# A change to a kernel

A Trainium2 kernel in raw Bass. Each change is traced through the code before it is run; then its result is given, and at the end why.

## The inputs

From the reference program:

~~~python
kernel_name = 'mk_seq_postln_d2_jaxref_r4_04b8f1'
~~~

The reference program's inputs, by name, type and shape:

~~~text
L0_attn_hidden_states: float32 [1, 2048, 512]
L0_attn_Wq: float32 [512, 512]
L0_attn_Wk: float32 [512, 512]
L0_attn_Wv: float32 [512, 512]
L0_attn_Wo: float32 [512, 512]
L0_attn_bank_weights: float32 [16, 4]
L0_attn_memories: float32 [4, 16, 32, 32]
L0_attn_memory_norms: float32 [4, 16, 32]
L0_ffn_wa: float32 [512, 16]
L0_ffn_rg: float32 [16, 512, 256]
L0_ffn_rgb: float32 [16, 256]
L0_ffn_rw1: float32 [16, 512, 256]
L0_ffn_rb1: float32 [16, 256]
L0_ffn_rw2: float32 [16, 256, 512]
L0_ffn_rb2: float32 [16, 512]
L0_ffn_sg: float32 [2, 512, 256]
L0_ffn_sgb: float32 [2, 256]
L0_ffn_sw1: float32 [2, 512, 256]
L0_ffn_sb1: float32 [2, 256]
L0_ffn_sw2: float32 [2, 256, 512]
L0_ffn_sb2: float32 [2, 512]
L1_attn_qw: float32 [512, 512]
L1_attn_qb: float32 [512]
L1_attn_kw: float32 [512, 512]
L1_attn_kb: float32 [512]
L1_attn_vw: float32 [512, 512]
L1_attn_vb: float32 [512]
L1_attn_fw1: float32 [32, 64]
L1_attn_fb1: float32 [64]
L1_attn_fw2: float32 [64, 64]
L1_attn_fb2: float32 [64]
L1_attn_ow: float32 [512, 512]
L1_attn_ob: float32 [512]
L1_ffn_gate_w: float32 [512, 64]
L1_ffn_bias: float32 [64]
L1_ffn_w_gate: float32 [64, 512, 192]
L1_ffn_w_up: float32 [64, 512, 192]
L1_ffn_w_down: float32 [64, 192, 512]
L1_ffn_ws_gate: float32 [512, 192]
L1_ffn_ws_up: float32 [512, 192]
L1_ffn_ws_down: float32 [192, 512]
~~~

## The kernel

This version passes the check below. Parts that the changes do not touch are left out, as marked.

~~~python
from contextlib import ExitStack
import numpy as np
import concourse.bass as bass
import concourse.mybir as mybir
F32 = mybir.dt.float32
F32R = mybir.dt.float32r
BF16 = mybir.dt.bfloat16
I32 = mybir.dt.int32
U32 = mybir.dt.uint32
ALU = mybir.AluOpType
ACT = mybir.ActivationFunctionType
AX = mybir.AxisListType
P = 128
# ... lines 14 to 17 left out
CH = 512
# ... lines 19 to 27 left out
        self.bank = [ctx.enter_context(nc.psum_tensor(f"bank{i}", [P, 512], F32)) for i in range(8)]
    def sem(self, name):
        self.sems.append(self.nc.alloc_semaphore(name=name))
        return self.sems[-1]
# ... lines 32 to 35 left out
    def sb(self, name, shape, dt=F32, ctx=None):
        return (ctx or self.ctx).enter_context(self.nc.sbuf_tensor(name, shape, dt))
def mm3(pe, out, a_hi, a_lo, b_hi, b_lo, start, stop):
    pe.matmul(out, a_hi, b_hi, start=start, stop=False)
    pe.matmul(out, a_hi, b_lo, start=False, stop=False)
    return pe.matmul(out, a_lo, b_hi, start=False, stop=stop)
# ... lines 42 to 66 left out
def ln_apply(k, vec, tile):
    return vec.tensor_scalar(k.x[:, tile, :], k.x[:, tile, :], k.mv[:, tile, 0:1], k.rstd[:, tile:tile + 1],
                             ALU.subtract, ALU.mult)
def attention0(k):
    nc, bank, io = k.nc, k.bank, k.io
    NB, G, HG, DH = 4, 4, 4, 32
    with ExitStack() as ctx:
        sb = lambda name, shape, dt=F32: k.sb("a0_" + name, shape, dt, ctx)
# ... lines 75 to 107 left out
        s_m, s_rn, s_comb = k.sem("a0_reads"), k.sem("a0_reads_weighted"), k.sem("a0_combined")
# ... lines 109 to 147 left out
        with nc.Block() as block:
# ... lines 149 to 190 left out
            def _(pe):
# ... lines 192 to 202 left out
                def query(c, m):
# ... lines 204 to 212 left out
                    for b in range(KD):
                        mm = mm3(pe, bank[2 + u % 2][:, :], wq_hi[:, b, m * P:(m + 1) * P], wq_lo[:, b, m * P:(m + 1) * P],
# ... lines 215 to 232 left out
                def read(v):
# ... lines 234 to 237 left out
                    mm3(pe, bank[4 + v % 2][:, :], sg_hi[:, s, g, tok], sg_lo[:, s, g, tok],
                        mem_hi[:, g, :], mem_lo[:, g, :], True, True).then_inc(s_m, 1)
# ... lines 240 to 245 left out
                def project(i):
# ... lines 247 to 251 left out
                    for b in range(KD):
                        mm = mm3(pe, bank[6][:, :], ct_hi[:, i % 2, b, :], ct_lo[:, i % 2, b, :],
# ... lines 254 to 257 left out
            def _(act):
# ... lines 259 to 269 left out
                def turned_hi(n, dst):
                    act.wait_ge(s_tps, n + 1)
                    act.activation(dst, bank[n % 2][:, :], ACT.Copy).then_inc(s_thi, 1)
# ... lines 273 to 294 left out
            def _(vec):
                def bank_weights():
# ... lines 297 to 303 left out
                    vec.tensor_tensor(by_n(bw), by_n(bw), over(bmax), ALU.subtract).then_inc(s_bsub, 1)
# ... lines 305 to 308 left out
                    vec.reciprocal(bsum[:, :, :], bsum[:, :, :]).then_inc(s_c, 1)
# ... lines 310 to 314 left out
                def memories():
# ... lines 316 to 323 left out
                    vec.tensor_tensor(nrm_lo, by_group, nrm_hi, ALU.subtract)
                    vec.wait_ge(s_whi, 1 + HG)
                    for h in range(HG):
                        r = slice(DH * h, DH * h + DH)
                        block_of = lambda a: a[r, :, :].rearrange("p g (n x) -> p (g n) x", n=NB)[:, :, r]
                        last = vec.tensor_tensor(block_of(mem_lo), mem_raw[r, :, :], block_of(mem_hi), ALU.subtract)
                    last.then_inc(s_split, 1)
                def turned_lo(n, src, dst):
                    vec.wait_ge(s_thi, n + 1)
                    vec.tensor_tensor(dst, bank[n % 2][:, :], src, ALU.subtract).then_inc(s_tlo, 1)
                def turn_x(c, b):
                    turned_lo(number["x", c, b], xt_hi[:, c % 2, b, :], xt_lo[:, c % 2, b, :])
                def query(c, m):
                    u = 4 * c + m
                    if u == 0:
                        vec.wait_ge(s_whi, 1)
                        vec.tensor_tensor(wq_lo[:, :, :], raw[:, :, :], wq_hi[:, :, :], ALU.subtract).then_inc(s_split, 1)
# ... lines 341 to 343 left out
                    if c >= 2 and m == 0:
                        vec.wait_ge(s_m, 16 * (c - 1))
# ... lines 346 to 349 left out
                    vec.tensor_tensor(sg_lo[:, c % 2, m, :], sg[:, u % 2, :], sg_hi[:, c % 2, m, :],
                                      ALU.subtract).then_inc(s_slo, 1)
                def weights(c):
# ... lines 353 to 362 left out
                    vec.reciprocal(w, w).then_inc(s_rw, 1)
# ... lines 364 to 367 left out
                def read(v):
                    c, j, g = v // 16, v // G % TC, v % G
                    vec.wait_ge(s_m, v + 1)
# ... lines 371 to 376 left out
                def turn_comb(i):
                    if i == 0:
                        vec.wait_ge(s_whi, 2 + HG)
                        vec.tensor_tensor(wo_lo[:, :, :], raw[:, :, :], wo_hi[:, :, :], ALU.subtract).then_inc(s_split, 1)
# ... lines 381 to 423 left out
def experts0_shared(k):
    nc, bank, io = k.nc, k.bank, k.io
    NS, FB = 2, F0 // P
# ... lines 427 to 434 left out
    with ExitStack() as ctx:
        sb = lambda name, shape, dt=F32: k.sb("s0_" + name, shape, dt, ctx)
# ... lines 437 to 471 left out
        by_group = lambda flat: flat[:, 0:NG0 * E0].rearrange("p (g e) -> p g e", e=E0)
# ... lines 473 to 490 left out
        with nc.Block() as block:
# ... lines 492 to 525 left out
            def _(pe):
# ... lines 527 to 534 left out
                def logits(c):
# ... lines 536 to 538 left out
                    for b in range(KD):
                        t = slice(c * CH, (c + 1) * CH)
                        mm = mm3(pe, bank[6 + c % 2][:, :], wa_hi[:, b, :], wa_lo[:, b, :], xt_hi[:, b, t], xt_lo[:, b, t], b == 0, b == KD - 1)
# ... lines 542 to 548 left out
                def gate_up(c, u):
# ... lines 550 to 559 left out
                    for a in range(2):
                        for b in range(KD):
                            mm = mm3(pe, bank[2 + 2 * a + n % 2][:, :], w1_hi[:, s, a, b, fs], w1_lo[:, s, a, b, fs],
# ... lines 563 to 573 left out
                def down(c):
# ... lines 575 to 579 left out
                    for i in range(4 * c, 4 * c + 4):
# ... lines 581 to 583 left out
                        for u in range(NU):
                            mm3(pe, bank[6 + i % 2][:, :], h_hi[:, u, t], h_lo[:, u, t], w2_hi[:, u, :], w2_lo[:, u, :],
# ... lines 586 to 629 left out
            def _(act):
# ... lines 631 to 660 left out
                for n in range(NC * NU):
# ... lines 662 to 668 left out
                    act.activation(ge[:, :], bank[2 + n % 2][:, :], ACT.Gelu, bias=gb[:, n % NU:n % NU + 1]).then_inc(s_ge, 1)
            @block.vector
            def _(vec):
# ... lines 672 to 677 left out
                def split_lo(n, lo, raw, hi):
                    vec.wait_ge(s_whi, n + 1)
                    vec.tensor_tensor(lo, raw, hi, ALU.subtract).then_inc(s_wlo, 1)
                def hidden(c, u):
# ... lines 682 to 693 left out
                    vec.tensor_tensor(h_lo[:, u, :], hfn, h_hi[:, u, :], ALU.subtract).then_inc(s_hlo, 1)
# ... lines 695 to 701 left out
                def top2():
# ... lines 703 to 721 left out
                    step(vec.reciprocal(rsum[:, :], rsum[:, :]))
# ... lines 723 to 732 left out
                def positions():
                    vec.wait_ge(s_pre, 1)
                    flat = lambda a: a[:, :, :].rearrange("p t e -> p (t e)")
                    step(vec.tensor_copy(flat(tot), bank[0][:, 256:512]))
                    step(vec.tensor_copy(flat(run_a), bank[0][:, 256:512]))
# ... lines 738 to 745 left out
                    step(vec.tensor_tensor(flat(b), flat(a), flat(tot), ALU.subtract))
                    sync()
                    step(vec.tensor_copy(groups[:, :], cnt_i[:, :]))
                    step(vec.tensor_tensor(flat(b), bank[0][:, 0:256], flat(b), ALU.add))
                    sync()
                    step(vec.tensor_tensor_scan(ends[:, :], ones16[:, :], groups[:, :], 0.0, ALU.mult, ALU.add))
                    step(vec.tensor_tensor(prod[:, :, :].rearrange("p (k t) e -> p k (t e)", k=2),
                                           onehot[:, :, :, :].rearrange("p k t e -> p k (t e)"),
                                           flat(b).unsqueeze(1).to_broadcast([P, 2, NT * E0]), ALU.mult))
                    sync()
                    step(vec.tensor_reduce(posk[:, :], prod[:, :, :], AX.X, ALU.add))
                    step(vec.tensor_tensor(start2[:, :], ends[:, :], groups[:, :], ALU.subtract))
# ... lines 758 to 810 left out
                for n in range(4 * NC):
                    vec.wait_ge(s_thi, n + 1)
                    t = slice(n // 4 * CH, (n // 4 + 1) * CH)
                    vec.tensor_tensor(xt_lo[:, n % 4, t], bank[n % 2][:, :], xt_hi[:, n % 4, t], ALU.subtract).then_inc(s_tlo, 1)
# ... lines 815 to 841 left out
def experts0_routed(k):
    nc, bank, io = k.nc, k.bank, k.io
    FB, S = F0 // P, GRP // P
    W = KD * F0
    with ExitStack() as ctx:
        sb = lambda name, shape, dt=F32: k.sb("e0_" + name, shape, dt, ctx)
# ... lines 848 to 851 left out
        bias = [sb(f"bias{p}", [P, 2 * FB]) for p in range(2)]
# ... lines 853 to 860 left out
        two = lambda name: [k.sem(f"e0_{name}{p}") for p in range(2)]
        s_w, s_v, s_g, s_y = two("gate_up_loaded"), two("down_loaded"), two("rows_gathered"), two("results_stored")
# ... lines 863 to 869 left out
        nothing = lambda h, p: None
        y_rows = k.y0.rearrange("(g s p) d -> g p s d", p=P, s=S)
        with nc.Block() as block:
# ... lines 873 to 902 left out
            def _(pe):
# ... lines 904 to 913 left out
                def gate_up(h, p):
# ... lines 915 to 919 left out
                    for a in range(2):
                        for f in range(FB):
                            for b in range(KD):
                                c = slice(a * W + b * F0 + f * P, a * W + b * F0 + f * P + P)
                                mm = mm3(pe, bank[2 + 2 * a + p][:, f * GRP:(f + 1) * GRP], w_hi[p][:, c], w_lo[p][:, c],
                                         xt_hi[p][:, b, :], xt_lo[p][:, b, :], b == 0, b == KD - 1)
                    mm.then_inc(s_gu, 1)
                def down(h, p):
# ... lines 928 to 932 left out
                    for s in range(S):
                        for f in range(FB):
                            t, c = slice(s * P, (s + 1) * P), slice(2 * W + f * D, 2 * W + (f + 1) * D)
                            mm = mm3(pe, bank[6 + s][:, :], h_hi[p][:, f, t], h_lo[p][:, f, t], w_hi[p][:, c], w_lo[p][:, c],
# ... lines 937 to 940 left out
            def _(act):
# ... lines 942 to 951 left out
                def gelu(h, p):
# ... lines 953 to 961 left out
                    for f in range(FB):
                        last = act.activation(ge[p][:, f, :], bank[2 + p][:, f * GRP:(f + 1) * GRP], ACT.Gelu, bias=bias[p][:, f:f + 1])
# ... lines 964 to 978 left out
            def _(vec):
                def split(h, p):
# ... lines 981 to 983 left out
                    vec.tensor_copy(bias[p][:, :], k.group_bias[:, bass.ds(g, 1), :].rearrange("p g a -> p (g a)")).then_inc(s_bias, 1)
                    vec.wait_ge(s_whi, g + 1)
                    vec.tensor_tensor(w_lo[p][:, 0:2 * W], raw[p][:, 0:2 * W], w_hi[p][:, 0:2 * W], ALU.subtract).then_inc(s_wlo, 1)
                    vec.wait_ge(s_thi, g + 1)
                    for q in range(2):
                        part = lambda a: a[p][:, 2 * q:2 * q + 2, :].rearrange("p b t -> p (b t)")
                        last = vec.tensor_tensor(part(xt_lo), bank[q][:, :], part(xt_hi), ALU.subtract)
                    last.then_inc(s_tlo, 1)
                def hidden(h, p):
                    g = 2 * h + p
                    vec.wait_ge(s_vhi, g + 1)
                    vec.tensor_tensor(w_lo[p][:, 2 * W:], raw[p][:, 2 * W:], w_hi[p][:, 2 * W:], ALU.subtract).then_inc(s_vlo, 1)
# ... lines 996 to 998 left out
                    for f in range(FB):
                        last = vec.scalar_tensor_tensor(hf[p][:, f, :], bank[4 + p][:, f * GRP:(f + 1) * GRP],
                                                        bias[p][:, FB + f:FB + f + 1], ge[p][:, f, :], ALU.add, ALU.mult)
# ... lines 1002 to 1007 left out
                    vec.tensor_tensor(h_lo[p][:, :, :], hf[p][:, :, :], h_hi[p][:, :, :], ALU.subtract).then_inc(s_hlo, 1)
                three_stages(vec, NG0, split, hidden, nothing)
H1, DH1, FM = 16, 32, 64
NP = H1 // 2
VA = 2 * (DH1 + 1)
def attention1(k):
    with ExitStack() as ctx:
        xt = tuple(k.sb("a1_xt_" + n, [P, KD, T], F32R, ctx) for n in ("hi", "lo"))
        sb = lambda name, shape, dt=F32: k.sb("a1_" + name, shape, dt, ctx)
        w = {"fw1_hi": sb("fw1_hi", [P, 4 * FM], F32R), "fw1_lo": sb("fw1_lo", [P, 4 * FM], F32R),
             "kv": sb("kv", [P, NP, VA]), "vsum": sb("vsum", [P, NP * VA]),
             "raw": sb("raw", [P, KD, D]),
             "fw2": sb("fw2", [P, P]), "fw2_t": sb("fw2_t", [P, P]),
             "fb2": sb("fb2", [P, 1]), "qb": sb("qb", [P, KD]), "fb1": sb("fb1", [P, 1]),
# ... lines 1022 to 1024 left out
def attention1_keys(k, xt, w):
    nc, bank, io = k.nc, k.bank, k.io
    xt_hi, xt_lo = xt
    fw1_hi, fw1_lo, kv, vsum = w["fw1_hi"], w["fw1_lo"], w["kv"], w["vsum"]
    CK, TK = 2 * P, 2
    with ExitStack() as ctx:
        sb = lambda name, shape, dt=F32: k.sb("k1_" + name, shape, dt, ctx)
# ... lines 1032 to 1038 left out
        part = sb("part", [P, 1])
# ... lines 1040 to 1044 left out
        vf = sb("vf", [P, NP * VA])
        v_hl = sb("v_hl", [P, 2, NP, 2, VA], F32R)
        v_hi, v_lo = v_hl[:, :, :, 0, :], v_hl[:, :, :, 1, :]
        SUMS = [(1, 6, 7)[q // 3] for q in range(NP)]
        sum_of = lambda q, l: slice(q % 3 * 2 * VA + l * VA, q % 3 * 2 * VA + (l + 1) * VA)
        yg = [sb(f"yg{n}", [P, 2, D]) for n in range(2)]
        ex, gf = sb("ex", [P, 2, CH]), sb("gf", [P, 2, CH])
        g_hi, g_lo = sb("g_hi", [P, 2, 2 * CH], F32R), sb("g_lo", [P, 2, 2 * CH], F32R)
        sem = lambda n: k.sem("k1_" + n)
# ... lines 1054 to 1066 left out
        heads = lambda a: a.rearrange("p (h e) -> p h e", e=DH1 + 1)
# ... lines 1068 to 1097 left out
        with nc.Block() as block:
            @block.sync
            def _(sp):
                sp.dma_start(raw[:, :, :], io["kw"].rearrange("(b p) n -> p b n", p=P)).then_inc(s_kw, 16)
                for h in range(4):
                    sp.dma_start(fw1_raw[h * DH1:(h + 1) * DH1, :], io["fw1"]).then_inc(s_fw, 16)
# ... lines 1104 to 1115 left out
                sp.dma_start(w["qb"][:, :], io["qb_t"]).then_inc(w["s_small"], 16)
# ... lines 1117 to 1119 left out
            def _(pool):
# ... lines 1121 to 1128 left out
                pool.memset(part[:, :], 0.0).then_inc(s_zero, 1)
# ... lines 1130 to 1135 left out
                pool.memset(part[0:1, :], 1.0).then_inc(s_zero, 1)
# ... lines 1137 to 1153 left out
                def tile_end(i):
                    for n in (2 * i, 2 * i + 1):
                        pool.wait_ge(s_ghi, n + 1)
                        part_of = slice((n % 2) * CH, (n % 2 + 1) * CH)
                        pool.tensor_tensor(g_lo[:, i % 2, part_of], gf[:, n % 2, :], g_hi[:, i % 2, part_of].bitcast(F32),
                                           ALU.subtract).then_inc(s_glo, 1)
                schedule(tile=tile, before_tile=tile_end, combine=combine, rstd=rstd)
            @block.tensor
            def _(pe):
# ... lines 1163 to 1174 left out
                def keys(n):
# ... lines 1176 to 1181 left out
                    for q in range(2):
                        m = slice((2 * half + q) * P, (2 * half + q + 1) * P)
                        for b in range(KD):
                            mm = mm3(pe, bank[2][:, q * CK:(q + 1) * CK], kw_hi[:, b, m], kw_lo[:, b, m],
                                     xt_hi[:, b, c * CK:(c + 1) * CK], xt_lo[:, b, c * CK:(c + 1) * CK], b == 0, b == KD - 1)
                    mm.then_inc(s_k, 1)
                def sums(i):
                    pe.wait_ge(s_glo, 2 * i + 2)
                    pe.wait_ge(s_vlo, i + 1)
                    for q in range(NP):
                        o, f = bank[SUMS[q]], slice(q * P, (q + 1) * P)
                        both = slice(sum_of(q, 0).start, sum_of(q, 1).stop)
                        pe.matmul(o[:, both], g_hi[:, i % 2, f], v_hl[:, i % 2, q, :, :].rearrange("p l v -> p (l v)"),
                                  start=i == 0 and q % 3 == 0, stop=False, skip_group_check=True)
                        mm = pe.matmul(o[:, sum_of(q, 0)], g_lo[:, i % 2, f], v_hi[:, i % 2, q, :], start=False, stop=i == NT - 1,
                                       skip_group_check=True)
                    mm.then_inc(s_kv, 1)
                def tile(i):
# ... lines 1200 to 1206 left out
                    for b in range(KD):
                        mm = mm3(pe, bank[3][:, :], xt_hi[:, b, i * P:(i + 1) * P], xt_lo[:, b, i * P:(i + 1) * P],
# ... lines 1209 to 1211 left out
                    for n in (2 * i, 2 * i + 1):
                        if i:
                            pe.wait_ge(s_gev, n - 1)
                        for a in range(2):
                            g = 2 * (n % 2) + a
                            o = bank[4 + n % 2][:, a * 256:(a + 1) * 256]
                            mm3(pe, o, k_hi[:, c % 2, g, t], k_lo[:, c % 2, g, t], fw1_hi[:, :], fw1_lo[:, :], True, False)
# ... lines 1219 to 1222 left out
            def _(act):
                def weight(sem, dst):
                    act.wait_ge(sem, 16)
                    act.activation(dst[:, :, :], raw[:, :, :], ACT.Copy).then_inc(s_whi, 1)
# ... lines 1227 to 1234 left out
                def keys(n):
# ... lines 1236 to 1239 left out
                    for q in range(2):
                        m = 2 * half + q
                        act.activation(k_hi[:, c % 2, m, :], bank[2][:, q * CK:(q + 1) * CK], ACT.Identity, bias=kb[:, m:m + 1]).then_inc(s_khi, 1)
                    if n == 1:
                        weight(s_vw, vw_hi)
                def tile(i):
# ... lines 1246 to 1248 left out
                    act.activation(v_hi[:, i % 2, :, :], vf[:, :].rearrange("p (q v) -> p q v", v=VA), ACT.Copy).then_inc(s_vhi, 1)
# ... lines 1250 to 1256 left out
                def tile_end(i):
                    if i >= 2:
                        act.wait_ge(s_kv, i - 1)
                    for n in (2 * i, 2 * i + 1):
                        act.wait_ge(s_gf, n + 1)
                        act.activation(g_hi[:, i % 2, (n % 2) * CH:(n % 2 + 1) * CH], gf[:, n % 2, :], ACT.Copy).then_inc(s_ghi, 1)
                schedule(turn, keys, tile, before_tile=tile_end)
            @block.vector
            def _(vec):
                def weight(n, raw_, hi, lo):
                    vec.wait_ge(s_whi, n)
                    vec.tensor_tensor(lo[:, :, :], raw_[:, :, :], hi[:, :, :], ALU.subtract).then_inc(s_wlo, 1)
                def feature_weights():
                    vec.wait_ge(s_fw, 64)
                    vec.wait_ge(s_zero, 11)
                    for h in range(4):
                        r, c = slice(h * DH1, (h + 1) * DH1), slice(h * FM, (h + 1) * FM)
                        vec.tensor_copy(fw1_hi[r, c], fw1_raw[r, :]).then_inc(s_c, 1)
                    vec.wait_ge(s_c, 4)
                    for h in range(4):
                        r, c = slice(h * DH1, (h + 1) * DH1), slice(h * FM, (h + 1) * FM)
                        vec.tensor_tensor(fw1_lo[r, c], fw1_raw[r, :], fw1_hi[r, c], ALU.subtract)
# ... lines 1279 to 1282 left out
                    vec.tensor_tensor(fb_lo[:, :], fb1[:, :], fb_hi[:, :], ALU.subtract).then_inc(s_c, 1)
# ... lines 1284 to 1286 left out
                    for h in range(4):
                        last = vec.scalar_tensor_tensor(fb_hl[:, h, :], fb_hi[:, :], part[:, 0:1], fb_lo[:, :], ALU.mult, ALU.add)
                    last.then_inc(s_wlo, 1)
                def turn(n):
                    c, half = n // 2, n % 2
                    vec.wait_ge(s_thi, n + 1)
                    part = lambda a: a[:, 2 * half:2 * half + 2, c * CK:(c + 1) * CK]
                    vec.tensor_tensor(part(xt_lo), bank[0][:, :].rearrange("p (b t) -> p b t", b=2), part(xt_hi), ALU.subtract).then_inc(s_tlo, 1)
                    if n == 1:
                        weight(1, raw, kw_hi, kw_lo)
                def keys(n):
# ... lines 1298 to 1301 left out
                    for q in range(2):
                        m = 2 * half + q
                        last = vec.scalar_tensor_tensor(k_lo[:, c % 2, m, :], bank[2][:, q * CK:(q + 1) * CK], kb[:, m:m + 1], k_hi[:, c % 2, m, :],
                                                        ALU.add, ALU.subtract)
# ... lines 1306 to 1310 left out
                def tile(i):
# ... lines 1312 to 1315 left out
                    vec.tensor_tensor(heads(vf[:, :])[:, :, 0:DH1], bank[3][:, :].rearrange("p (h e) -> p h e", e=DH1),
                                      vb[:, :].rearrange("p (h e) -> p h e", e=DH1), ALU.add).then_inc(s_vf, 1)
                    vec.wait_ge(s_vhi, i + 1)
                    vec.tensor_tensor(v_lo[:, i % 2, :, :], vf[:, :].rearrange("p (q v) -> p q v", v=VA), v_hi[:, i % 2, :, :],
                                      ALU.subtract).then_inc(s_vlo, 1)
# ... lines 1321 to 1337 left out
                for lo in range(2):
                    for q in range(NP):
                        for h in range(2):
                            r, c = slice(h * FM, (h + 1) * FM), slice(h * (DH1 + 1), (h + 1) * (DH1 + 1))
# ... lines 1342 to 1347 left out
                        last.then_inc(s_out, 1)
                        vec.wait_ge(s_out, 1)
def attention1_queries(k, xt, w):
    nc, bank, io = k.nc, k.bank, k.io
    xt_hi, xt_lo = xt
    fw1_hi, fw1_lo = w["fw1_hi"], w["fw1_lo"]
    HV = NP * VA // 2
    CQ = 256
    NQ, TQ = T // CQ, CQ // P
    NU = NQ * KD
    with ExitStack() as ctx:
        sb = lambda name, shape, dt=F32: k.sb("q1_" + name, shape, dt, ctx)
        raw, fw2, fw2_t, fb2 = w["raw"], w["fw2"], w["fw2_t"], w["fb2"]
# ... lines 1361 to 1367 stand in the diff
        q_hi, q_lo = sb("q_hi", [P, 2, CQ], F32R), sb("q_lo", [P, 2, CQ], F32R)
        ex, gf = sb("ex", [P, 2, 2 * CQ]), sb("gf", [P, 2, 2 * CQ])
        g_hi, g_lo = sb("g_hi", [P, 2, NP * CQ], F32R), sb("g_lo", [P, 2, NP * CQ], F32R)
        num = (w["kv"][:, :, :].rearrange("p q v -> p (q v)"), w["vsum"][:, :])
        den = sb("den", [P, 2, H1])
        at_hi, at_lo = sb("at_hi", [P, 2, D], F32R), sb("at_lo", [P, 2, D], F32R)
        attn = raw
        sem = lambda n: k.sem("q1_" + n)
        s_qw, s_small, s_ow, s_obl = w["s_qw"], w["s_small"], sem("ow_loaded"), sem("ob_loaded")
        s_zero, s_ps, s_b, s_kv2, s_m = (sem(n) for n in ("zeroed", "memory_products", "bias_made", "kv2_made", "memory"))
        s_kv2p = sem("kv2_first_part")
        s_whi, s_wlo, s_ob = sem("weight_hi"), sem("weight_split"), sem("ob_added")
# ... lines 1380 to 1385 stand in the diff
        flat = lambda a: a[:, :, :].rearrange("p q v -> p (q v)")
        def schedule(query, features, features_hi, numerator, turn, project):
            query(0)
            for u in range(NU + KD + 1):
                if u + 1 < NU:
                    query(u + 1)
                if u < NU:
                    features(u)
                if 1 <= u <= NU:
                    features_hi(u - 1)
                i = TQ * (u // KD - 1)
                work = {1: ((numerator, i),), 2: ((numerator, i + 1), (turn, i)),
                        3: ((project, i), (turn, i + 1)), 0: ((project, i - 1),)}[u % KD]
# ... lines 1399 to 1401 left out
        with nc.Block() as block:
# ... lines 1403 to 1412 left out
            def _(pool):
# ... lines 1414 to 1418 left out
                def features_lo(u):
                    c, m = u // KD, u % KD
                    f = slice(2 * m * CQ, (2 * m + 2) * CQ)
                    pool.wait_ge(s_ghi, u + 1)
                    pool.tensor_tensor(g_lo[:, c % 2, f], gf[:, u % 2, :], g_hi[:, c % 2, f].bitcast(F32), ALU.subtract).then_inc(s_glo, 1)
                def project(i):
                    if i % TC == TC - 1:
                        pool.wait_ge(s_stat, 2 * (i + 1))
                        ln_rstd(k, pool, i - TC + 1, TC, s_var, s_rstd, i // TC)
                idle = lambda n: None
                schedule(idle, idle, features_lo, numerator, idle, project)
            @block.tensor
            def _(pe):
                def query(u):
                    c, m = u // KD, u % KD
                    t = slice(c * CQ, (c + 1) * CQ)
                    if u == 0:
                        pe.wait_ge(s_wlo, 1)
# ... lines 1437 to 1443 stand in the diff
                    pe.wait_ge(s_qlo, u + 1)
                    if u >= 2:
                        pe.wait_ge(s_gev, u - 1)
                    for a in range(2):
                        f = slice(a * P, (a + 1) * P)
                        mm = mm3(pe, bank[2 + u % 2][:, a * CQ:(a + 1) * CQ], fw1_hi[:, f], fw1_lo[:, f], q_hi[:, u % 2, :], q_lo[:, u % 2, :],
                                 True, True)
                    mm.then_inc(s_g, 1)
                def numerator(i):
                    c = i // TQ
                    if i == 0:
                        pe.wait_ge(s_m, 6)
# ... lines 1456 to 1466 stand in the diff
                    if i:
                        pe.wait_ge(s_tlo, i)
                    for b in range(KD):
                        mm = pe.transpose(bank[6][:, b * P:(b + 1) * P], attn[:, i % 2, b * P:(b + 1) * P], k.ident[:, :])
                    mm.then_inc(s_tps, 1)
                def project(i):
                    if i == 0:
                        pe.wait_ge(s_wlo, 2)
                    pe.wait_ge(s_tlo, i + 1)
                    if i:
                        pe.wait_ge(s_res, i)
                    for b in range(KD):
                        f = slice(b * P, (b + 1) * P)
                        mm = mm3(pe, bank[7][:, :], at_hi[:, i % 2, f], at_lo[:, i % 2, f], ow_hi[:, b, :], ow_lo[:, b, :],
                                 b == 0, b == KD - 1)
                    mm.then_inc(s_o, 1)
                def memory_in():
                    pe.wait_ge(s_small, 16 * 9)
                    pe.wait_ge(s_zero, 2)
                    pe.matmul(bank[6][:, HV:HV + 2], fw2[:, :], ones[:, 0:2], start=True, stop=True).then_inc(s_ps, 1)
                    for a in range(2):
                        pe.matmul(bank[4 + a][:, 0:HV], ones[:, :], vsum[:, a * HV:(a + 1) * HV], start=True, stop=True).then_inc(s_ps, 1)
                        pe.matmul(bank[6 + a][:, 0:HV], fw2[:, :], flat(kv)[:, a * HV:(a + 1) * HV], start=True, stop=True).then_inc(s_ps, 1)
                def memory_out():
                    pe.wait_ge(s_kv2, 4)
                    pe.wait_ge(s_b, 2)
                    for a in range(2):
                        pe.matmul(bank[4 + a][:, 0:HV], fw2_t[:, :], flat(kv2)[:, a * HV:(a + 1) * HV], start=True, stop=True).then_inc(s_ps, 1)
                        pe.matmul(bank[6 + a][:, 0:HV], b_cols[:, :], flat(kv2)[:, a * HV:(a + 1) * HV], start=True, stop=True).then_inc(s_ps, 1)
                def query_and_memory(u):
                    query(u)
                    if u == 0:
                        memory_out()
                memory_in()
                schedule(query_and_memory, features, lambda u: None, numerator, turn, project)
            @block.scalar
            def _(act):
                def query(u):
                    m = u % KD
# ... lines 1506 to 1512 stand in the diff
                        act.wait_ge(s_gf, u - 1)
                        act.wait_ge(s_glo, u - 1)
                    act.activation(ex[:, u % 2, :], bank[2 + u % 2][:, :], ACT.Exp, bias=fb1[:, 0:1])
                    act.activation(gf[:, u % 2, :], bank[2 + u % 2][:, :], ACT.Relu, bias=fb1[:, 0:1]).then_inc(s_gev, 1)
                def features_hi(u):
                    c, m = u // KD, u % KD
                    act.wait_ge(s_gf, u + 1)
                    if c >= 2:
                        act.wait_ge(s_n, TQ * (c - 1))
                    act.activation(g_hi[:, c % 2, 2 * m * CQ:(2 * m + 2) * CQ], gf[:, u % 2, :], ACT.Copy).then_inc(s_ghi, 1)
                def turn(i):
                    act.wait_ge(s_tps, i + 1)
# ... lines 1525 to 1532 left out
                act.activation(qw_hi[:, :, :], raw[:, :, :], ACT.Copy).then_inc(s_whi, 1)
# ... lines 1534 to 1536 left out
            def _(vec):
                def memory_sums():
                    vec.wait_ge(s_ps, 5)
                    vec.tensor_tensor(b_vec[:, :], fb2[:, :], bank[6][:, HV:HV + 1], ALU.subtract).then_inc(s_b, 1)
                    vec.wait_ge(s_b, 1)
                    vec.tensor_scalar(b_cols[:, :], ones[:, :], b_vec[:, 0:1], None, ALU.mult).then_inc(s_b, 1)
                    pairs = lambda t, c: t.rearrange("p (q v) -> p q v", v=VA)[:, :, c]
                    for a in range(2):
                        for h in range(2):
                            r, c = slice(h * FM, (h + 1) * FM), slice(h * (DH1 + 1), (h + 1) * (DH1 + 1))
                            vec.tensor_scalar(kv2[r, 4 * a:4 * a + 4, c], pairs(bank[4 + a][r, 0:HV], c), b_vec[r, 0:1], None,
                                              ALU.mult).then_inc(s_kv2p, 1)
                    for a in range(2):
                        for h in range(2):
                            r, c = slice(h * FM, (h + 1) * FM), slice(h * (DH1 + 1), (h + 1) * (DH1 + 1))
                            vec.wait_ge(s_kv2p, 2 * a + h + 1)
                            vec.tensor_tensor(kv2[r, 4 * a:4 * a + 4, c], kv2[r, 4 * a:4 * a + 4, c], pairs(bank[6 + a][r, 0:HV], c),
# ... lines 1554 to 1567 stand in the diff
                        vec.wait_ge(s_whi, 1)
                        vec.tensor_tensor(qw_lo[:, :, :], raw[:, :, :], qw_hi[:, :, :], ALU.subtract).then_inc(s_wlo, 1)
                        memory_sums()
                    if u == 1:
                        memory()
                    vec.wait_ge(s_qhi, u + 1)
# ... lines 1574 to 1580 stand in the diff
                    vec.scalar_tensor_tensor(gf[:, u % 2, :], ex[:, u % 2, :], 1.0, gf[:, u % 2, :], ALU.min, ALU.add).then_inc(s_gf, 1)
                def divide(i):
                    if i == 0:
                        vec.wait_ge(s_whi, 2)
                        vec.tensor_tensor(ow_lo[:, :, :], raw[:, :, :], ow_hi[:, :, :], ALU.subtract).then_inc(s_wlo, 1)
# ... lines 1586 to 1599 stand in the diff
                    vec.tensor_tensor(attn[:, s, :].rearrange("p (h e) -> p h e", e=DH1), nh[:, :, 0:DH1],
                                      den[:, s, :].unsqueeze(2).to_broadcast([P, H1, DH1]), ALU.mult).then_inc(s_at, 1)
                def split(i):
                    vec.wait_ge(s_thi, i + 1)
                    vec.tensor_tensor(at_lo[:, i % 2, :], bank[6][:, :], at_hi[:, i % 2, :], ALU.subtract).then_inc(s_tlo, 1)
                def residual(i):
                    vec.wait_ge(s_o, i + 1)
                    vec.wait_ge(s_ob, i + 1)
                    vec.tensor_tensor(k.x[:, i, :], bank[7][:, :], k.x[:, i, :], ALU.add).then_inc(s_res, 1)
                    vec.wait_ge(s_res, i + 1)
                    ln_stats(k, vec, i, s_stat, i)
                def apply(c):
                    vec.wait_ge(s_rstd, c + 1)
# ... lines 1613 to 1626 left out
def experts1_shared(k):
    nc, bank, io = k.nc, k.bank, k.io
# ... lines 1629 to 1635 left out
    with ExitStack() as ctx:
        sb = lambda name, shape, dt=F32: k.sb("s1_" + name, shape, dt, ctx)
# ... lines 1638 to 1641 left out
        bias = sb("bias", [P, E1])
# ... lines 1643 to 1672 left out
        sem = lambda n: k.sem("s1_" + n)
# ... lines 1674 to 1695 left out
        with nc.Block() as block:
            @block.sync
            def _(sp):
                sp.dma_start(gw_raw[:, :, :], io["gate_w"].rearrange("(b p) n -> p b n", p=P)).then_inc(s_gw, 16)
                sp.dma_start(bias[:, :], io["bias"].partition_broadcast(P)).then_inc(s_b, 16)
# ... lines 1701 to 1720 left out
            def _(pool):
# ... lines 1722 to 1737 left out
                def gate_up(u):
# ... lines 1739 to 1745 left out
                    pool.tensor_tensor(h_lo[:, u % 2, :], hf[:, u % 2, :], h_hi[:, u % 2, :].bitcast(F32), ALU.subtract).then_inc(s_hlo, 1)
# ... lines 1747 to 1754 left out
            def _(pe):
# ... lines 1756 to 1763 left out
                def logits(c):
# ... lines 1765 to 1767 left out
                    for b in range(KD):
                        t = slice(c * CH, (c + 1) * CH)
                        mm = mm3(pe, bank[6 + c % 2][:, :], gw_hi[:, b, :], gw_lo[:, b, :], xt_hi[:, b, t], xt_lo[:, b, t], b == 0, b == KD - 1)
# ... lines 1771 to 1777 left out
                def gate_up(u):
# ... lines 1779 to 1785 left out
                    for a in range(2):
                        fs = slice(a * F1 + f * HF1, a * F1 + (f + 1) * HF1)
                        for b in range(KD):
                            mm = mm3(pe, bank[2 + 2 * a + f][0:HF1, :], w1_hi[:, b, fs], w1_lo[:, b, fs],
                                     xt_hi[:, b, t], xt_lo[:, b, t], b == 0, b == KD - 1)
                    mm.then_inc(s_gu, 1)
                def down(c):
# ... lines 1793 to 1797 left out
                    for i in range(4 * c, 4 * c + 4):
# ... lines 1799 to 1801 left out
                        for f in range(2):
                            mm = mm3(pe, bank[6][:, :], h_hi[:, f, t], h_lo[:, f, t], w2_hi[:, f, :], w2_lo[:, f, :],
# ... lines 1804 to 1878 left out
            def _(vec):
# ... lines 1880 to 1885 left out
                def split_lo(n, lo, raw, hi):
                    vec.wait_ge(s_whi, n + 1)
                    vec.tensor_tensor(lo, raw, hi, ALU.subtract).then_inc(s_wlo, 1)
                def choose():
                    vec.wait_ge(s_b, 16)
                    vec.wait_ge(s_sc, 2)
                    step(vec.tensor_tensor(biased[:, :, :], scores[:, :, :], bias[:, :].unsqueeze(1).to_broadcast([P, NT, E1]), ALU.add))
# ... lines 1893 to 1948 left out
                    step(vec.reciprocal(wsum[:, :], wsum[:, :]))
# ... lines 1950 to 1962 left out
                def positions():
# ... lines 1964 to 1971 left out
                    step(vec.tensor_tensor(posk[:, :, :], place_top[:, :, 0:K1], code_top[:, :, 0:K1], ALU.subtract))
# ... lines 1973 to 1987 left out
                for n in range(4 * NC):
                    vec.wait_ge(s_thi, n + 1)
                    t = slice(n // 4 * CH, (n // 4 + 1) * CH)
                    vec.tensor_tensor(xt_lo[:, n % 4, t], bank[n % 2][:, :], xt_hi[:, n % 4, t], ALU.subtract).then_inc(s_tlo, 1)
# ... lines 1992 to 1998 left out
def experts1_routed(k):
    nc, bank, io = k.nc, k.bank, k.io
    with ExitStack() as ctx:
        U, NX = 8, 4
        two = lambda name, shape, dt=F32: [k.sb(f"e1_{name}{p}", shape, dt, ctx) for p in range(2)] * (U // 2)
        four = lambda name, shape, dt=F32: [k.sb(f"e1_{name}{p}", shape, dt, ctx) for p in range(NX)] * (U // NX)
        w1_raw = [k.w1_first] + [k.sb(f"e1_w1_raw{p}", [P, KD, 2 * F1], F32, ctx) for p in range(1, U)]
        w1_hi, w1_lo = two("w1_hi", [P, KD, 2 * F1], F32R), two("w1_lo", [P, KD, 2 * F1], F32R)
# ... lines 2007 to 2010 left out
        xt_hi, xt_lo = two("xt_hi", [P, KD * CAP], F32R), two("xt_lo", [P, KD * CAP], F32R)
        weight = four("weight", [CAP, 1])
        si, hf = two("si", [CAP, F1]), two("hf", [CAP, 2 * P])
        own = lambda p: slice(p % 2 * (2 * P - F1), p % 2 * (2 * P - F1) + F1)
        other = lambda p: slice(F1, 2 * P) if p % 2 == 0 else slice(0, 2 * P - F1)
        ht_hi, ht_lo = two("ht_hi", [P, 2 * CAP], F32R), two("ht_lo", [P, 2 * CAP], F32R)
        y = four("y", [CAP, D])
        sem = lambda n: k.sem("e1_" + n)
# ... lines 2019 to 2029 left out
        nothing = lambda h, p: None
        past = lambda h, p, n: not (isinstance(h, int) and U * h + p < n)
        added = lambda h, p: 16 * (U // 2 * h + p // 2)
        with nc.Block() as block:
# ... lines 2034 to 2076 left out
            def _(pe):
# ... lines 2078 to 2084 left out
                def gate_up(h, p):
# ... lines 2086 to 2090 left out
                    for b in range(KD):
                        c = slice(b * CAP, (b + 1) * CAP)
                        mm = mm3(pe, bank[2 + p % 2][0:CAP, 0:2 * F1], xt_hi[p][:, c], xt_lo[p][:, c], w1_hi[p][:, b, :], w1_lo[p][:, b, :],
# ... lines 2094 to 2104 left out
                def down(h, p):
# ... lines 2106 to 2110 left out
                    for f in range(2):
                        c = slice(f * CAP, (f + 1) * CAP)
                        mm = mm3(pe, bank[6 + p % 2][0:CAP, :], ht_hi[p][:, c], ht_lo[p][:, c], w2_hi[p][:, p % 2 + f, :], w2_lo[p][:, p % 2 + f, :],
# ... lines 2114 to 2154 left out
            def _(vec):
                def weights_lo(h, p):
                    e = U * h + p
                    vec.wait_ge(s_whi, e + 1)
                    vec.tensor_tensor(w1_lo[p][:, :, :], w1_raw[p][:, :, :], w1_hi[p][:, :, :], ALU.subtract).then_inc(s_wlo, 1)
                def turned_lo(h, p):
                    e = U * h + p
                    vec.wait_ge(s_thi, e + 1)
                    vec.tensor_tensor(xt_lo[p][:, :], bank[p % 2][:, 0:KD * CAP], xt_hi[p][:, :], ALU.subtract).then_inc(s_tlo, 1)
# ... lines 2164 to 2166 left out
                def hidden_lo(h, p):
                    vec.wait_ge(s_hh, U * h + p + 1)
                    vec.tensor_tensor(ht_lo[p][:, :], bank[4 + p % 2][:, 0:2 * CAP], ht_hi[p][:, :], ALU.subtract).then_inc(s_hlo, 1)
                def hidden(h, p):
# ... lines 2171 to 2176 left out
                    vec.tensor_tensor(w2_lo[p][:, mine(p), :], w2_raw[p][:, mine(p), :], w2_hi[p][:, mine(p), :], ALU.subtract).then_inc(s_vlo, 1)
# ... lines 2178 to 2242 left out
def layouts(inputs):
# ... lines 2244 to 2250 left out
    names = {
# ... lines 2252 to 2259 left out
        "kb_t": blocks(l1("kb")), "qb_t": blocks(l1("qb")), "fw2_t": l1("fw2").T,
# ... lines 2261 to 2267 left out
    for n in ("gate_w", "bias", "ws_gate", "ws_up", "ws_down"):
# ... lines 2269 to 2280 left out
~~~

## The check

Each version is built for the chip and then run in the instruction-level simulator with its race detector on. The run must end, and the outputs must be finite and agree with the reference within bounds. A version can fail by a data race, a semaphore race, a deadlock, NaN or inf, wrong values, a read of memory that it has not written, or a refusal by the build. The simulator fills memory that was never written with NaN and refuses most reads of bytes that still belong to an earlier tile.

## Change 1, to the kernel above

~~~diff
--- before.py
+++ after.py
@@ -1361,7 +1361,11 @@
         kv, vsum, qb, fb1 = w["kv"], w["vsum"], w["qb"], w["fb1"]
         b_vec, b_cols, ones = sb("b_vec", [P, 1]), sb("b_cols", [P, P]), sb("ones", [P, P])
         kv2 = sb("kv2", [P, NP, VA])
-        m_hi, m_lo, cq = sb("m_hi", [P, NP, VA], F32R), sb("m_lo", [P, NP, VA], F32R), sb("cq", [P, NP * VA])
+        m_hl, cq = sb("m_hl", [P, NP, 2, VA], F32R), sb("cq", [P, NP * VA])
+        m_hi, m_lo = m_hl[:, :, 0, :], m_hl[:, :, 1, :]
+        NUMS = [(1, 4, 5)[q // 3] for q in range(NP)]
+        num_of = lambda q, l: slice((q % 3 * 2 + l) * VA, (q % 3 * 2 + l + 1) * VA)
+        in_bank = [[q for q in range(NP) if NUMS[q] == n] for n in (1, 4, 5)]
         qw_hi, qw_lo = sb("qw_hi", [P, KD, D], F32R), sb("qw_lo", [P, KD, D], F32R)
         ow_hi, ow_lo = sb("ow_hi", [P, KD, D], F32R), sb("ow_lo", [P, KD, D], F32R)
         ob = sb("ob", [P, D])
@@ -1380,6 +1384,7 @@
         s_q, s_qhi, s_qlo = sem("queries"), sem("queries_hi"), sem("queries_split")
         s_g, s_gev, s_gf, s_ghi, s_glo = sem("features"), sem("features_read"), sem("features_made"), sem("features_hi"), sem("features_lo")
         s_n, s_nev, s_den, s_at = sem("num"), sem("num_read"), sem("den"), sem("attn")
+        s_clip = sem("den_clipped")
         s_tps, s_thi, s_tlo = sem("turned"), sem("turned_hi"), sem("turned_lo")
         s_o, s_res = sem("out"), sem("residual")
         s_stat, s_var, s_rstd, s_ln = sem("stats"), sem("var"), sem("rstd"), sem("normed")
@@ -1437,7 +1442,7 @@
                     if u >= 2:
                         pe.wait_ge(s_qlo, u - 1)
                     for b in range(KD):
-                        mm = mm3(pe, bank[u % 2][:, 0:CQ], qw_hi[:, b, m * P:(m + 1) * P], qw_lo[:, b, m * P:(m + 1) * P],
+                        mm = mm3(pe, bank[0][:, u % 2 * CQ:(u % 2 + 1) * CQ], qw_hi[:, b, m * P:(m + 1) * P], qw_lo[:, b, m * P:(m + 1) * P],
                                  xt_hi[:, b, t], xt_lo[:, b, t], b == 0, b == KD - 1)
                     mm.then_inc(s_q, 1)
                 def features(u):
@@ -1456,11 +1461,13 @@
                     if i % TQ == 0:
                         pe.wait_ge(s_glo, KD * (c + 1))
                     if i:
-                        pe.wait_ge(s_nev, i)
+                        pe.wait_ge(s_nev, 3 * i)
                     for q in range(NP):
                         t = slice(q * CQ + i % TQ * P, q * CQ + (i % TQ + 1) * P)
-                        mm = mm3(pe, bank[4 + q // 4][:, q % 4 * VA:(q % 4 + 1) * VA], g_hi[:, c % 2, t], g_lo[:, c % 2, t],
-                                 m_hi[:, q, :], m_lo[:, q, :], True, True)
+                        both = slice(num_of(q, 0).start, num_of(q, 1).stop)
+                        pe.matmul(bank[NUMS[q]][:, both], g_hi[:, c % 2, t], m_hl[:, q, :, :].rearrange("p l v -> p (l v)"),
+                                  start=True, stop=False)
+                        mm = pe.matmul(bank[NUMS[q]][:, num_of(q, 0)], g_lo[:, c % 2, t], m_hi[:, q, :], start=False, stop=True)
                     mm.then_inc(s_n, 1)
                 def turn(i):
                     pe.wait_ge(s_at, i + 1)
@@ -1506,7 +1513,7 @@
                     act.wait_ge(s_q, u + 1)
                     if u >= 2:
                         act.wait_ge(s_g, u - 1)
-                    act.activation(q_hi[:, u % 2, :], bank[u % 2][:, 0:CQ], ACT.Identity, bias=qb[:, m:m + 1]).then_inc(s_qhi, 1)
+                    act.activation(q_hi[:, u % 2, :], bank[0][:, u % 2 * CQ:(u % 2 + 1) * CQ], ACT.Identity, bias=qb[:, m:m + 1]).then_inc(s_qhi, 1)
                 def features(u):
                     act.wait_ge(s_g, u + 1)
                     if u >= 2:
@@ -1554,14 +1561,15 @@
                                               ALU.add).then_inc(s_kv2, 1)
                 def memory():
                     vec.wait_ge(s_ps, 9)
+                    by_pair = lambda t: t.rearrange("p (q v) -> p q v", v=VA)
                     for a in range(2):
                         part = slice(a * HV, (a + 1) * HV)
                         vec.tensor_copy(cq[:, part], bank[6 + a][:, 0:HV]).then_inc(s_m, 1)
-                        vec.tensor_copy(flat(m_hi)[:, part], bank[4 + a][:, 0:HV]).then_inc(s_m, 1)
+                        vec.tensor_copy(m_hi[:, 4 * a:4 * a + 4, :], by_pair(bank[4 + a][:, 0:HV])).then_inc(s_m, 1)
                     vec.wait_ge(s_m, 4)
                     for a in range(2):
-                        part = slice(a * HV, (a + 1) * HV)
-                        vec.tensor_tensor(flat(m_lo)[:, part], bank[4 + a][:, 0:HV], flat(m_hi)[:, part], ALU.subtract).then_inc(s_m, 1)
+                        vec.tensor_tensor(m_lo[:, 4 * a:4 * a + 4, :], by_pair(bank[4 + a][:, 0:HV]), m_hi[:, 4 * a:4 * a + 4, :],
+                                          ALU.subtract).then_inc(s_m, 1)
                 def query(u):
                     if u == 0:
                         vec.wait_ge(s_zero, 2)
@@ -1574,7 +1582,7 @@
                     if u >= 2:
                         vec.wait_ge(s_g, u - 1)
                     m = u % KD
-                    vec.scalar_tensor_tensor(q_lo[:, u % 2, :], bank[u % 2][:, 0:CQ], qb[:, m:m + 1], q_hi[:, u % 2, :],
+                    vec.scalar_tensor_tensor(q_lo[:, u % 2, :], bank[0][:, u % 2 * CQ:(u % 2 + 1) * CQ], qb[:, m:m + 1], q_hi[:, u % 2, :],
                                              ALU.add, ALU.subtract).then_inc(s_qlo, 1)
                 def features(u):
                     vec.wait_ge(s_gev, u + 1)
@@ -1586,14 +1594,21 @@
                         vec.wait_ge(s_wlo, 2)
                     vec.wait_ge(s_n, i + 1)
                     s = i % 2
-                    for a in range(2):
-                        part = slice(a * HV, (a + 1) * HV)
-                        vec.tensor_tensor(num[s][:, part], bank[4 + a][:, 0:HV], cq[:, part], ALU.add).then_inc(s_den, 1)
-                    vec.wait_ge(s_den, 4 * i + 2)
+                    for qs in in_bank:
+                        parts = bank[NUMS[qs[0]]][:, 0:2 * VA * len(qs)].rearrange("p (q l v) -> p q l v", l=2, v=VA)
+                        dst = num[s][:, qs[0] * VA:(qs[-1] + 1) * VA].rearrange("p (q v) -> p q v", v=VA)
+                        part = cq[:, qs[0] * VA:(qs[-1] + 1) * VA].rearrange("p (q v) -> p q v", v=VA)
+                        vec.tensor_tensor(dst, parts[:, :, 1, :], part, ALU.add).then_inc(s_clip, 1)
+                    vec.wait_ge(s_clip, 4 * i + 3)
+                    for qs in in_bank:
+                        parts = bank[NUMS[qs[0]]][:, 0:2 * VA * len(qs)].rearrange("p (q l v) -> p q l v", l=2, v=VA)
+                        dst = num[s][:, qs[0] * VA:(qs[-1] + 1) * VA].rearrange("p (q v) -> p q v", v=VA)
+                        vec.tensor_tensor(dst, dst, parts[:, :, 0, :], ALU.add).then_inc(s_nev, 1)
+                    vec.wait_ge(s_nev, 3 * i + 3)
                     nh = num[s].rearrange("p (h e) -> p h e", e=DH1 + 1)
-                    vec.tensor_scalar(den[:, s, :], nh[:, :, DH1], 1e-6, None, ALU.max).then_inc(s_nev, 1)
-                    vec.wait_ge(s_nev, i + 1)
-                    vec.reciprocal(den[:, s, :], den[:, s, :]).then_inc(s_den, 2)
+                    vec.tensor_scalar(den[:, s, :], nh[:, :, DH1], 1e-6, None, ALU.max).then_inc(s_clip, 1)
+                    vec.wait_ge(s_clip, 4 * i + 4)
+                    vec.reciprocal(den[:, s, :], den[:, s, :]).then_inc(s_den, 4)
                     vec.wait_ge(s_den, 4 * i + 4)
                     if i >= 2:
                         vec.wait_ge(s_tps, i - 1)
~~~

### Trace

1. The hunks, in order.
 - Hunk 1: `m_hi`, `m_lo` become views of one tile `m_hl` [P, NP, 2, VA]; adds `NUMS`, `num_of`, `in_bank`. VA = 66, NP = 8, HV = 264.
 - Hunk 2: adds semaphore `s_clip`.
 - Hunk 3: PE `query` writes a half of `bank[0]` instead of `bank[u % 2]`.
 - Hunk 4: PE `numerator` uses banks 1, 4, 5, with two matmuls per pair; its wait becomes `3 * i`.
 - Hunk 5: ACT `query` reads the half of `bank[0]`.
 - Hunk 6: DVE `memory` writes `m_hi` and `m_lo` through strided views.
 - Hunk 7: DVE `query` reads the half of `bank[0]`.
 - Hunk 8: DVE `divide` becomes two rounds over three banks, with `s_clip`, `s_nev` and `s_den` recounted.

2. Shapes of hunk 1. `m_hl` holds 8·2·66 words, the same bytes as the two old tiles, so space does not change. `NUMS` is 1,1,1,4,4,4,5,5. `num_of(0,0)` = 0:66, `num_of(0,1)` = 66:132, and `num_of(2,1)` = 330:396. The widest bank use is 396 of 512 words. `in_bank` is [0,1,2], [3,4,5], [6,7]. All of it fits in one bank per matmul.

3. Are the new operands written before use? `memory` copies bank 4+a, viewed as 4 pairs by 66, into `m_hi[:, 4a:4a+4, :]`: a = 0 gives pairs 0–3 and a = 1 gives pairs 4–7. `m_lo` is written likewise after `vec.wait_ge(s_m, 4)`. The increments of `s_m` total 2·2 + 2 = 6, and `numerator` waits `s_m` at 6 for i = 0. The joined view `m_hl[:, q, :, :]` of 132 contiguous words is therefore complete. Each `tensor_tensor` here has one PSUM input, which is the legal number for VectorE.

4. Does the sum keep its three terms? The first matmul computes g_hi·m_hi into `num_of(q, 0)` and g_hi·m_lo into `num_of(q, 1)`. The second adds g_lo·m_hi onto the first part. Its `start=False` finds the written bits set by the matmul directly before it on the in-order PE. The next pair's `start=True` clears bits of the whole bank, as the Trainium skill's PSUM page states, but only bits and not data; the earlier pair already has its second matmul. Pairs 0, 1, 2 in bank 1 thus stay correct. `divide` adds part 1, `cq` and part 0, which is the same total.

5. Could the group bookkeeping object? `both` opens 132 columns with `stop=False`, and only 66 of them see `stop=True`. The passing `sums` carries `skip_group_check=True`; the new pair does not. What that check does with the unclosed half is not in the printed lines, and the Trainium skill says only that `last_mm` has no effect in hardware. This stays a minor risk.

6. Counts in `divide`. For i = 0, three increments bring `s_clip` to 3 and the wait is 3; three bring `s_nev` to 3 and the wait is 3; the clip brings `s_clip` to 4 and the wait is 4; the reciprocal brings `s_den` to 4 and the wait is 4. For i = 5, `s_clip` goes from 20 to 23 and 24, `s_nev` to 18, `s_den` to 24. All agree. PE `numerator(i)` waits `3 * i`, so every bank read of tile i−1, both rounds, has finished before banks 1, 4, 5 are rewritten. The in-place second round waits on the first through `s_clip`. The division closes.

7. Who else uses bank 1 here? The old `query` did, and it has moved to bank 0. `memory_in` and `memory_out` use 4 to 7, `features` 2 and 3, `turn` 6, `project` 7. No clash shows between the numerators and these, since `s_m` at 6 follows the last `memory` reads of banks 4 and 5.

8. Bank 0 now holds both query slots: u even in columns 0:256, u odd in 256:512. The question is whether PE can write one half while ACT or DVE reads the other. PE runs `query(0)`, then `memory_out`, then `query(1)`. In `query(1)`, `if u >= 2` is false and `if u == 0` is false, so it has no wait of its own. `memory_out` waits `s_kv2` at 4 and `s_b` at 2.

9. Do those waits imply that the reads of u = 0 are done? On DVE, `query(0)` calls `memory_sums()` first, which raises `s_b` and `s_kv2`, and only afterwards runs `vec.wait_ge(s_qhi, u + 1)` and the `q_lo` instruction reading `bank[0][:, 0:256]`. Thus `s_kv2` = 4 comes before that read. ACT's `query(0)` waits only `s_q` at 1, and nothing PE waits on before `query(1)` carries `s_qhi`. PE's `query(1)` into columns 256:512 is therefore unordered with both reads of columns 0:256.

10. A later trip. PE issues `features(0)`, waiting `s_qlo` at 1, then `query(2)` waiting `s_qlo` at 1. That proves u = 0 has been read. ACT's `query(1)` waits `s_q` at 2 and reads columns 256:512 of bank 0; DVE's read for u = 1 follows it. `query(2)` writes columns 0:256 with neither `s_qhi` at 2 nor `s_qlo` at 2 required. The same holds at a middle trip: `query(10)` needs `s_qlo` at 9, while u = 9 (needing 10) is still being read. The last query likewise waits only for the slot two back.

11. Do disjoint columns excuse this? The old code gave each slot its own bank, so the lag of two was enough. The Trainium skill's PSUM page says that TensorE writes and ScalarE or VectorE accesses in one bank and quadrant collide even at disjoint columns. All 128 partitions are used on both sides, so every quadrant is shared. The ACT read of slot u+1 beside the DVE read of slot u meets the same rule, since `act.wait_ge(s_g, u - 1)` leaves them unordered too.

12. Weighing. The numerators, their counts and the new tile layout come out sound; the unclosed group half is uncertain. The unordered PE write beside ACT and DVE reads of bank 0 exists from `query(1)` on and recurs on every later trip. The forecast is a PSUM bank conflict in bank 0, reported as a data race.

Verdict before the run: it fails with a data race (chance of passing: 14 in 100).

### Result

The version failed with a data race.

~~~text
PsumBankConflict: PSUM bank conflict (core 0): PE WRITE(bank0) and the earlier Activation READ(bank0) both use PSUM bank 0, partitions 0-31, and nothing orders them: the earlier instruction is Activation instruction #559 and engine PE is only synchronized with Activation instructions through #558.
Prior Instruction I-8841 : ACT Activation wait:S[q1_queries]>=1 out=[dt.float32r@q1_q_hi_set:[[512, 128], [1, 256]]] in=[dt.float32@bank0_set:[[512, 128], [1, 256]], dt.float32@a1_qb_set:[[4, 128], [1, 1]], 1, 0] func=ActivationFunctionType.Identity  update:S[q1_queries_hi]++1
Current Instruction I-7580 :  PE Matmult out=[dt.float32@bank0_set+256:[[512, 128], [1, 256]]] in=[dt.float32r@a1_xt_hi_set:[[8192, 128], [1, 256]], dt.float32r@q1_qw_hi_set+128:[[2048, 128], [1, 128]]] start_tensor_calc=True stop_tensor_calc=False tile_size=(128, 128) tile_position=(0, 0) 
~~~

## Trying a fix

Steps 8 and 9 found it: PE's write at `bank0_set+256` is `query(1)`, and Activation instruction #559 is the `q_hi` read of columns 0:256. PE must wait for every read of the preceding query; `s_qlo` at u supplies that, because DVE's read follows `s_qhi`.

~~~diff
--- before.py
+++ after.py
@@ -1440,6 +1440,6 @@
                     if u == 0:
                         pe.wait_ge(s_wlo, 1)
-                    if u >= 2:
-                        pe.wait_ge(s_qlo, u - 1)
+                    if u:
+                        pe.wait_ge(s_qlo, u)
                     for b in range(KD):
                         mm = mm3(pe, bank[0][:, u % 2 * CQ:(u % 2 + 1) * CQ], qw_hi[:, b, m * P:(m + 1) * P], qw_lo[:, b, m * P:(m + 1) * P],
~~~

Each `query(u)` now starts after both reads of u-1, and ACT's next read waits on `s_q`, so all three engines take turns in bank 0. `features(u)` already waits for the same count that `query(u + 1)` now needs, and those reads need only earlier PE work, so a deadlock is unlikely. The remaining risk is a fault hidden until now in `numerator`, above all the half of `both` that never sees `stop=True`. Chance of passing: 77 in 100.

The patched version passed the check.

The run confirms that `query(u)` waiting `s_qlo` at u orders every access to bank 0, with no deadlock and with the numerators as changed; the patched version was not run on a chip. The patch cures the fault. It gives up the overlap of PE's `query(u + 1)` with the ACT and DVE reads of slot u, and no part of the change.

## Why change 1 failed

The deciding rule, from the Trainium skill's PSUM page, is that engines conflict per bank and 32-partition quadrant, even at disjoint columns. Before the change, slots u and u+1 lay in different banks, and `pe.wait_ge(s_qlo, u - 1)` covered the last reader of the bank being rewritten. If the accesses overlap on a chip, that page gives a collision error and mostly wrong read data; not run.

The trace in hindsight. The forecast before the first run was right. Steps 9 and 11 decided it: step 9 found the unordered pair and step 11 supplied the bank rule. Step 5 left open the missing `skip_group_check`; the patched version issues the same joined matmul with `stop=False` and no such flag, and it passed, so that doubt closes for the build and the simulator. Step 11 also named ACT's read of slot u+1 beside DVE's read of slot u. The message does not report that pair, and the PE wait orders it too: ACT needs `s_q` from `query(u + 1)`, which now waits for DVE's read of slot u.

To carry over. When a change packs two rotating PSUM slots into one bank on the same 32-partition quadrants, check that each write also waits for the readers of the other slot, and that readers on two engines are ordered. A wait that lags by two slots protects separate banks, not column halves of one.
